# A change to a kernel

A Trainium2 kernel in raw Bass. Each change is traced through the code before it is run; then its result is given, and at the end why.

## The inputs

From the reference program:

~~~python
kernel_name = 'mk_sandwich_d1_jaxref_r4_043234'
_drawn_inputs = setup_inputs
def setup_inputs(seed: int=0):
    np.random.seed(seed)
    _w = jnp.asarray
    def _L0_attn_setup():
        import jax, jax.numpy as jnp
        import numpy as np
        D_MODEL = 256
        N_HEADS = 32
        HEAD_DIM = D_MODEL // N_HEADS
        EPS = 1e-05
        key = jax.random.key(seed)
        ks = jax.random.split(key, 6)
        B, S = (2, 512)
        scale = 1.0 / np.sqrt(D_MODEL)
        return {'x': jax.random.normal(ks[0], (B, S, D_MODEL), dtype=jnp.float32), 'Wqkv_w': jax.random.normal(ks[1], (3 * D_MODEL, D_MODEL), dtype=jnp.float32) * scale, 'Wqkv_b': jax.random.normal(ks[2], (3 * D_MODEL,), dtype=jnp.float32) * 0.01, 'gn_w': jnp.ones((D_MODEL,), dtype=jnp.float32), 'gn_b': jnp.zeros((D_MODEL,), dtype=jnp.float32), 'out_w': jax.random.normal(ks[3], (D_MODEL, D_MODEL), dtype=jnp.float32) * scale, 'out_b': jax.random.normal(ks[4], (D_MODEL,), dtype=jnp.float32) * 0.01}
    _L0_attn_in = _L0_attn_setup()
    def _L0_ffn_setup():
        import jax, jax.numpy as jnp
        import numpy as np
        TOP_K = 2
        def _ffn(x, gw, uw, dw):
            return jax.nn.silu(x @ gw.T) * (x @ uw.T) @ dw.T
        key = jax.random.key(seed)
        ks = jax.random.split(key, 8)
        w = lambda k, shape: jax.random.normal(k, shape, jnp.float32) * 0.02
        return dict(x=jax.random.normal(ks[0], (4, 512, 256), jnp.float32), gate_w=w(ks[1], (8, 256)), expert_gate=w(ks[2], (8, 704, 256)), expert_up=w(ks[3], (8, 704, 256)), expert_down=w(ks[4], (8, 256, 704)), shared_gate=w(ks[5], (704, 256)), shared_up=w(ks[6], (704, 256)), shared_down=w(ks[7], (256, 704)))
    _L0_ffn_in = _L0_ffn_setup()
    _d = {'L0_attn_x': _L0_attn_in['x'], 'L0_attn_Wqkv_w': _L0_attn_in['Wqkv_w'], 'L0_attn_Wqkv_b': _L0_attn_in['Wqkv_b'], 'L0_attn_gn_w': _L0_attn_in['gn_w'], 'L0_attn_gn_b': _L0_attn_in['gn_b'], 'L0_attn_out_w': _L0_attn_in['out_w'], 'L0_attn_out_b': _L0_attn_in['out_b'], 'L0_ffn_gate_w': _L0_ffn_in['gate_w'], 'L0_ffn_expert_gate': _L0_ffn_in['expert_gate'], 'L0_ffn_expert_up': _L0_ffn_in['expert_up'], 'L0_ffn_expert_down': _L0_ffn_in['expert_down'], 'L0_ffn_shared_gate': _L0_ffn_in['shared_gate'], 'L0_ffn_shared_up': _L0_ffn_in['shared_up'], 'L0_ffn_shared_down': _L0_ffn_in['shared_down']}
    _x0 = _d['L0_attn_x']
    _d['L0_attn_x'] = jax.random.normal(jax.random.fold_in(jax.random.key(seed), 1), (8, 512, 256), dtype=_x0.dtype)
    del _x0
    return _d
def setup_inputs(seed=0):
    import zlib
    import numpy as np
    out = dict(_drawn_inputs(seed))
    spreads = {'L0_attn_gn_w': (1.0, 0.2), 'L0_attn_gn_b': (0.0, 0.1)}
    factors = {}
    for name, (base, spread) in spreads.items():
        noise = np.random.default_rng([zlib.crc32(name.encode()), seed]).standard_normal(out[name].shape)
        drawn = base * np.exp(spread * noise) if base else spread * noise
        out[name] = jnp.asarray(drawn.astype(out[name].dtype))
    for name, factor in factors.items():
        out[name] = (out[name] * factor).astype(out[name].dtype)
    return out
~~~

## The kernel

This version passes the check below. Parts that the changes do not touch are left out, as marked.

~~~python
from contextlib import ExitStack
import concourse.bass as bass
from concourse import mybir
F32 = mybir.dt.float32
F16 = mybir.dt.float16
I32 = mybir.dt.int32
BF16 = mybir.dt.bfloat16
ALU = mybir.AluOpType
ACT = mybir.ActivationFunctionType
AX = mybir.AxisListType
P = 128
B, S, D = 8, 512, 256
HD = 8
TOK = B * S
NT = S // P
KD = D // P
E = 8
F = 704
FC = 6
GU = 2 * F
GJ = GU // P
TW = 256
TT = TW // P
NTILE = 2 * TOK // TW + E - 1
NCOL = NTILE * TT
NTB = TOK // P
EPS = 1e-5
X_SCALE = 2.0 ** 11
SLOT_GU = 2 * KD * GU
SLOT_DN = FC * 2 * D
NSLOT = E + 1
NPRE = 7
ORDER = [("ctx",), ("G", 0), ("ctx_out",), ("G", 1), ("channel_stats",), ("H", 0), ("group_mean",), ("G", 2), ("H", 1), ("D", 0),
# ... lines 34 to 40 left out
START = [(-1, "busy", 9), (-1, "ln1_stats"), (-1, "busy", 1), (-1, "ln1_apply"), (-1, "turn1"), (-1, "busy", 8), (-1, "turn1_out"), (-1, "q"), (-1, "q_out"), (-1, "kv", 0),
# ... lines 42 to 49 left out
PE_FIRST, PE_SECOND = tuple(range(B)), (0, B - 1)
def turned_before(b, by_pe):
    n = sum(c < b for c in by_pe)
    return n, b - n
FIRST_HALF = ("ln1_stats", "ln1_apply", "turn1", "turn1_out", "q", "q_out", "kv", "kv_out", "state", "state_out")
PART_B = ((0, B - 1), (B - 1, B))
PART = tuple((NT * lo, NT * hi) for lo, hi in PART_B)
LAST_ORDER = [("ctx",), ("G", 0), ("ctx_out",), ("G", 1), ("channel_stats",), ("H", 0), ("group_mean",), ("H", 1), ("G", 2), ("group_var",),
         ("G", 3), ("H", 2), ("G", 4), ("ctx_norm",), ("H", 3), ("H", 4), ("out",), ("route_probs", 0), ("G", 5), ("lno_stats",),
         ("D", 0), ("G", 6), ("H", 5), ("G", 7), ("D", 1), ("D", 2), ("lno_apply",), ("G", 8), ("route_norm", 0), ("route_top1", 0), ("D", 3), ("H", 6),
         ("x2",), ("H", 7), ("D", 4), ("H", 8), ("D", 5), ("ln2_apply",), ("route_top2", 0), ("H", 9), ("D", 6), ("G", 9), ("D", 7),
         ("turn2",), ("G", 10), ("xhl",), ("H", 10), ("rows2",), ("G", 11), ("D", 8), ("logits",), ("H", 11), ("route_slots", 0), ("D", 9), ("logits_out",),
         ("D", 10), ("route_probs", 1), ("D", 11), ("route_weights", 0), ("route_positions", 0)]
TAIL = [("G", 0), ("H", 0), ("one_lo", 0), ("route_norm", 1), ("G", 1), ("route_top1", 1), ("G", 2), ("H", 1), ("D", 0), ("route_top2", 1), ("G", 3),
        ("H", 2), ("D", 1), ("route_slots", 1), ("one_lo", 1), ("route_weights", 1), ("G", 4), ("H", 3), ("D", 2), ("route_positions", 1), ("one_hi", 0),
        ("G", 5), ("H", 4), ("D", 3), ("one_lo", 2), ("one_lo", 3), ("invert", 0), ("invert", 1), ("G", 6), ("H", 5), ("D", 4), ("one_lo", 4), ("one_lo", 5),
        ("G", 7), ("H", 6), ("D", 5), ("invert", 2), ("invert", 3), ("one_lo", 6), ("one_lo", 7), ("one_hi", 1), ("G", 8), ("H", 7),
        ("invert", 4), ("invert", 5), ("invert", 6), ("invert", 7), ("route_indices", 0), ("D", 6), ("G", 9), ("H", 8), ("D", 7), ("route_counts",), ("G", 10),
        ("H", 9), ("D", 8), ("G", 11), ("H", 10), ("D", 9), ("H", 11), ("D", 10), ("D", 11), ("route_segments",), ("route_order",)]
PREP_AT = ((1, 4, 6, 8, 10, 19, 21, 23, 24, 26), (25, 27, 29, 30, 32, 33, 35, 37, 38, 39))
PREP_STEPS = (("max", 0), ("max", 1), ("max", 2), ("diag", 0), ("spread", 0), ("scale", 0), ("prep", 0), ("prep", 1), ("prep", 2), ("prep", 3))
LATE = {divmod(at, FC): (step[0], s, step[1]) for s in range(NPRE, NSLOT) for at, step in zip(PREP_AT[s - NPRE], PREP_STEPS)}
HOT_AT = (3, 5, 7, 9, 11, 13, 15, 17)
LATE |= {divmod(at, FC): ("one_hi", 0, g) for g, at in enumerate(HOT_AT)}
LATE |= {(0, 2): ("table", 0, 0)}
LATE |= {divmod(HOT_AT[-1] + 3, FC): ("indices", 0, 0)}
INVERT_AT = {divmod(at + 2, FC): g for g, at in enumerate(HOT_AT)}
GROUP = 4
DONE = [min(GROUP * b + 11, NTILE) for b in range(B)]
CTX, GMEAN, GVAR, OUT, TURN1, QU, TURN2, STATE, LOGIT = 0, 2, 3, 4, 6, 8, 14, 16, 17
KV_USES = [10, 11, 12, 13]
BANK = {CTX: 0, CTX + 1: 1, GMEAN: 2, GVAR: 3, OUT: 0, OUT + 1: 1, TURN1: 2, TURN1 + 1: 3, QU: 2, QU + 1: 3,
        10: 0, 11: 1, 12: 2, 13: 3, TURN2: 0, TURN2 + 1: 1, STATE: 2, LOGIT: 3}
USES_FIRST = [TURN1, TURN1 + 1, QU, QU + 1] + KV_USES + [STATE]
USES_SECOND = [CTX, CTX + 1, GMEAN, GVAR, OUT, OUT + 1, TURN2, TURN2 + 1, LOGIT]
TERMS = [(k, hw, hx) for k in range(KD) for hw, hx in ((0, 0), (0, 1), (1, 0))]
USES = {"ctx": (CTX, CTX + 1), "group_mean": (GMEAN,), "group_var": (GVAR,), "out": (OUT, OUT + 1), "turn1": (TURN1, TURN1 + 1), "q": (QU, QU + 1),
        "turn2": (TURN2, TURN2 + 1), "state": (STATE,), "logits": (LOGIT,)}
PROGRAM = [(step[0], step[1:]) for step in START]
PROGRAM += [(b, step) for b in range(1, B - 1) for step in ORDER if b < NPRE or not step[0].startswith("prep")]
PROGRAM += [(B - 1, step) for step in LAST_ORDER]
BANK_USES = [(b, n) for b, step in PROGRAM if not (step[0] == "turn1" and b + 1 not in PE_FIRST or step[0] == "turn2" and b not in PE_SECOND) for n in ((KV_USES[step[1]],) if step[0] == "kv" else USES.get(step[0], ()))]
def build(nc, x_in, gu_in, dn_in, wqkv_in, wout_in, cols_in, out):
    xf = x_in.rearrange("b s d -> (b s) d")
    of = out.rearrange("b s d -> (b s) d")
    with ExitStack() as ctx:
        def sb(name, cols, dt=F32, parts=P):
            return ctx.enter_context(nc.sbuf_tensor(name, [parts, cols], dt))
        def sem(name):
            return ctx.enter_context(nc.semaphore(name))
        xn2_d = nc.dram_tensor("xn2_d", (TOK, D + E), F32, kind="Internal").ap()
        x2_d = nc.dram_tensor("x2_d", (TOK, D), F32, kind="Internal").ap()
        acc_d = nc.dram_tensor("acc_d", (TOK + TT * P, D), F32, kind="Internal").ap()
# ... lines 103 to 119 left out
        NB = 6
# ... lines 121 to 175 left out
        LAST = len(PART) - 1
        def part_of(a, n, per=E):
            return a[:, PART[n][0] * per:PART[n][1] * per]
        OHB = NT
        OHG = NTB // OHB
        STATIC = E * TT
        REST = NCOL - STATIC
# ... lines 183 to 198 left out
        ps = [ctx.enter_context(nc.psum_tensor(f"ps{i}", [P, 512], F32)) for i in range(8)]
# ... lines 200 to 268 left out
        y_stored = sem("y_stored")
        rt_link = sem("rt_link")
        diff_made = sem("diff_made")
        exp_made = sem("exp_made")
        m_made = sem("m_made")
        counted = sem("counted")
        ranked = sem("ranked")
        rank_read = sem("rank_read")
        eid_made = sem("eid_made")
        first_hi_made = sem("first_hi_made")
        rest_hi_made = sem("rest_hi_made")
        onehot_lo_made = sem("onehot_lo_made")
        comb_made = sem("comb_made")
        comb_stored = sem("comb_stored")
        first_used = sem("first_used")
        rest_used = sem("rest_used")
        idx_made = sem("idx_made")
        idxc_made = sem("idxc_made")
        xg_loaded = [sem("xg_loaded0"), sem("xg_loaded1")]
        xt_turned = [sem("xt_turned0"), sem("xt_turned1")]
        idxs_made = sem("idxs_made")
        yw_made = sem("yw_made")
        scattered = sem("scattered")
        x2_loaded = sem("x2_loaded")
        x2_end_loaded = sem("x2_end_loaded")
        acc_loaded = sem("acc_loaded")
        acc_end_loaded = [sem("acc_end_loaded0"), sem("acc_end_loaded1")]
        order_made = sem("order_made")
        order_spread = sem("order_spread")
        last_loaded = sem("last_loaded")
        late_link = sem("late_link")
        mid_link = sem("mid_link")
        end_link = sem("end_link")
        cmb_ve = sem("cmb_ve")
        cmb_rstd = sem("cmb_rstd")
        cmb_nmr = sem("cmb_nmr")
        cmb_norm = sem("cmb_norm")
# ... lines 306 to 309 left out
        def wait(eng, s, value):
            if not (isinstance(value, int) and value <= 0):
                eng.wait_ge(s, value)
        def slot_gu(slot, h, k, j, n=1):
            return wgu[:, bass.ds(slot * SLOT_GU + ((h * KD + k) * GJ + j) * P, n * P)]
        def slot_dn(slot, c, h):
            return wdn[:, bass.ds(slot * SLOT_DN + (h * FC + c) * D, D)]
        def piece_of(slot, h, n):
            if n < KD:
                at = slot * SLOT_GU + (h * KD + n) * GU
                return wgu[:, at:at + GU]
            at = slot * SLOT_DN + (h * FC + (n - KD) * FC // 2) * D
            return wdn[:, at:at + FC // 2 * D]
        def staged(gu, dn, n):
            return gu[:, n * GU:(n + 1) * GU] if n < KD else dn[:, (n - KD) * FC // 2 * D:(n - KD + 1) * FC // 2 * D]
        def scale_of(slot, n, lo=0, hi=P):
            return sc[lo:hi, bass.ds(slot * 4 + n, 1)]
        def x1_ready(eng, b):
            n, m = turned_before(b, PE_FIRST)
            if b in PE_FIRST:
                eng.wait_ge(xq_lo, KD * (n + 1))
            else:
                eng.wait_ge(x1_turned, 16 * NT * (m + 1))
        def x2_count(b):
            n, m = turned_before(b, PE_SECOND)
            return (xhl_made, KD * (n + 1)) if b in PE_SECOND else (x2_turned, 16 * NT * (m + 1))
        def x2_ready(eng, b):
            eng.wait_ge(*x2_count(b))
        def passed(eng):
            eng.sem_inc(wait_passed, 1)
        READ = {LOGIT: (logits_made, 1, 1), STATE: (state_made, 1, 1), GMEAN: (gmean_made, 1, 1), GVAR: (gvar_made, 1, 1)}
# ... lines 341 to 343 left out
        def rank_bank(n):
            return max_ps[:, 2 * P + E * PART[n][0]:2 * P + E * PART[n][1]]
        def inverted(n):
            return (att_ps[1][:, 0:STATIC], att_ps[3][:, 2 * P:2 * P + REST])[n]
        def y_bank(u, tt):
            return y_ps[u][:, tt * D:(tt + 1) * D]
        def att_bank(n):
            return att_ps[BANK[n]]
# ... lines 352 to 364 left out
        def use_done(eng, b, n):
            eng.wait_ge(att_done, BANK_USES.index((b, n)) + 1)
        NG = 4
        block = ctx.enter_context(nc.Block())
        @block.sync
        def _(sp):
            def load_x(b):
                sp.dma_start(xn, xf[bass.ds(b * S, S), :].rearrange("(t p) d -> p t d", p=P)).then_inc(x_loaded, 16)
            load_x(0)
            sp.dma_start(colg[:, 0:KD * E + 12], cols_in).then_inc(gate_loaded, 16)
            sp.dma_start(early, wqkv_in.rearrange("p (k c) -> p k c", k=KD)).then_inc(wqkv_staged, 16)
            sp.dma_start(attw[:, 1536:2048], wout_in).then_inc(setup_loaded, 16)
            def load_stage(s, gu, dn):
                sp.dma_start(gu, gu_in[s]).then_inc(stage_loaded, 16)
                sp.dma_start(dn, dn_in[s]).then_inc(stage_loaded, 16)
            def stage_slot(s):
                sp.wait_ge(prep_lo, s * NG)
                load_stage(s, stg_gu, stg_dn)
            def turn1(b):
                sp.wait_ge(rows1_made, turned_before(b, PE_FIRST)[1] + 1)
                use_done(sp, b - 2, KV_USES[NT - 1])
                for t in range(NT):
                    sp.dma_start_transpose(xq.rearrange("p h k s -> p (h k) s")[:, :, t * P:(t + 1) * P],
                                           rows1[:, t].rearrange("p h d -> p (h d)")).then_inc(x1_turned, 16)
            def turn2(b):
                sp.wait_ge(rows2_made, b + 1)
                if b > 1:
                    sp.wait_ge(gu_done, 2 * FC * (b - 1))
                for t in range(NT):
                    sp.dma_start_transpose(xhl_v[b % 2].rearrange("p h k s -> p (h k) s")[:, :, t * P:(t + 1) * P],
                                           rows2[:, t].rearrange("p h d -> p (h d)")).then_inc(x2_turned, 16)
            def batch(b):
                if b > 0:
                    sp.wait_ge(rows2_made, b)
                    if b - 1 in PE_SECOND:
                        use_done(sp, b - 1, TURN2 + 1)
                sp.dma_start(xres, xf[bass.ds(b * S, S), :].rearrange("(t p) d -> p t d", p=P)).then_inc(xres_loaded, 16)
                if b < B - 1 and b + 1 not in PE_FIRST:
                    turn1(b + 1)
                sp.wait_ge(x2_made, b + 1)
                sp.dma_start(x2_d[bass.ds(b * S, S), :].rearrange("(t p) d -> p t d", p=P), xres).then_inc(x2_stored, 16)
                if not isinstance(b, int) or b > 0:
                    store_shared(2 * b - 2)
                if b in PE_SECOND:
                    sp.wait_ge(rows2_made, b + 1)
                else:
                    turn2(b)
                sp.dma_start(xn2_d[bass.ds(b * S, S), 0:D].rearrange("(t p) d -> p t d", p=P),
                             rows2.rearrange("p t h d -> p t (h d)").bitcast(F32)).then_inc(xn2_stored, 16)
                if not isinstance(b, int) or b < B - 1:
                    if not isinstance(b, int) or b < B - 2:
                        use_done(sp, b, STATE)
                        load_x(b + 2)
                    if b < NPRE:
                        stage_slot(b + 1)
                if not isinstance(b, int) or b > 0:
                    store_shared(2 * b - 1)
            def store_shared(t):
                sp.wait_ge(y_made, (t + 3) * TT)
                sp.dma_start(acc_d[bass.ds(t * TW, TW), :].rearrange("(t p) d -> p t d", p=P),
                             ysb[:, :].rearrange("p (t d) -> p t d", t=TT)).then_inc(y_stored, 16)
            load_stage(0, stg_gu, stg_dn)
# ... lines 427 to 431 left out
            sp.wait_ge(x2_stored, B * 16)
            sp.wait_ge(xn2_stored, B * 16)
            sp.wait_ge(rows2_made, B)
            x2_ready(sp, B - 1)
            def store_comb(n):
                sp.wait_ge(comb_made, n + 1)
                lo, hi = PART[n]
                sp.dma_start(xn2_d[lo * P:hi * P, D:D + E].rearrange("(t p) e -> p t e", p=P),
                             part_of(r_t, n).rearrange("p (t e) -> p t e", e=E)).then_inc(comb_stored, 16)
            store_comb(0)
            store_comb(LAST)
            store_shared(2 * B - 2)
            for s in range(NPRE + 1, E):
                stage_slot(s)
            def batch_rows(src, n):
                return src[n * S:(n + 1) * S, :].rearrange("(p t) d -> p t d", t=NT)
            def turn_x(i):
                r = i % 2
                sp.wait_ge(xg_loaded[r], 16 * (i + 2 - r))
                sp.wait_ge(gu_done, FC * (2 * B - 2 if i < 2 else 2 * B + i - 1))
                for t in range(TT):
                    sp.dma_start_transpose(xt16[:, r].rearrange("p h k s -> p (h k) s")[:, :, t * P:(t + 1) * P],
                                           xg[:, r, t, 0:D].bitcast(F16)).then_inc(xt_turned[r], 16)
            def load_mid(b):
                if b > 0:
                    sp.wait_ge(out_stored, 16 * b)
                sp.dma_start(x2_mid, batch_rows(x2_d, b)).then_inc(x2_loaded, 16)
                sp.wait_ge(scattered, 16 * TT * DONE[b])
                sp.dma_start(y_mid, batch_rows(acc_d, b)).then_inc(acc_loaded, 16)
            def store_mid(b):
                sp.wait_ge(out_made, b + 1)
                sp.dma_start(batch_rows(of, b), x2_mid).then_inc(out_stored, 16)
            for i in range(NTILE):
                if i == 5:
                    sp.wait_ge(rest_used, OHG)
                    sp.dma_start(last_gu, gu_in[E]).then_inc(last_loaded, 16)
                    sp.dma_start(last_dn, dn_in[E]).then_inc(last_loaded, 16)
                turn_x(i)
                if i == 1:
                    store_shared(2 * B - 1)
# ... lines 472 to 488 left out
        def _(pool):
# ... lines 490 to 496 left out
            g.iota(iota_i, pattern=[[1, P]], base=0, channel_multiplier=0).then_inc(link_p, 1)
            pool.wait_ge(link_p, 7)
            g.affine_select(out=ident[:, :], in_=ident[:, :], compare_op=ALU.not_equal, fill=1.0, base=0,
                            pattern=[[-1, P]], channel_multiplier=1).then_inc(const_made, 1)
# ... lines 501 to 503 left out
            g.affine_select(out=m3, in_=m3, compare_op=ALU.is_ge, fill=0.0, base=0,
                            pattern=[[-HD, P // HD], [0, HD]], channel_multiplier=1).then_inc(link_p, 1)
            pool.wait_ge(link_p, 8)
            g.affine_select(out=m3, in_=m3, compare_op=ALU.is_ge, fill=0.0, base=HD - 1,
                            pattern=[[HD, P // HD], [0, HD]], channel_multiplier=-1).then_inc(const_made, 1)
# ... lines 509 to 511 left out
            g.iota(posi[:, E:2 * E], pattern=[[TOK, E]], base=0, channel_multiplier=0).then_inc(link_p, 1)
            pool.wait_ge(link_p, 11)
            g.tensor_copy(tokf[:, :], lohi_i[:, 0:NTB]).then_inc(const_made, 1)
            g.tensor_copy(rev[:, :], posi[:, 0:E]).then_inc(const_made, 1)
            g.tensor_copy(row_i[:, 0:1], lohi_i[:, 0:1]).then_inc(const_made, 1)
            def route_constants():
                g.tensor_copy(expert_at, posi[:, E:2 * E]).then_inc(const_made, 1)
                pool.wait_ge(const_made, 2)
                g.tensor_copy(upper16, upper[:, :]).then_inc(const_made, 1)
            def root(n, b, cols):
                pool.wait_ge(ve_made[n], b + 1)
                g.tensor_tensor(rstd[n][:, 0:cols], ve[n][:, 0:cols], mhalf[:, 0:cols], ALU.pow).then_inc(rstd_made[n], 1)
            def make_pick():
                g.memset(pick_f, 1.0).then_inc(pick_link, 1)
                pool.wait_ge(pick_link, 1)
                g.affine_select(out=pick_f, in_=pick_f, compare_op=ALU.is_ge, fill=0.0, base=0,
                                pattern=[[-3, NB], [0, P]], channel_multiplier=1).then_inc(pick_link, 1)
                pool.wait_ge(pick_link, 2)
                root(LN1, 0, NT)
                pool.wait_ge(xn_made, 1)
                g.affine_select(out=pick_f, in_=pick_f, compare_op=ALU.is_ge, fill=0.0, base=2,
                                pattern=[[3, NB], [0, P]], channel_multiplier=-1).then_inc(pick_link, 1)
                pool.wait_ge(pick_link, 3)
                g.tensor_copy(bias_blocks, pick_f.rearrange("p n m -> p (n m)")).then_inc(pick_made, 1)
            for b, step in PROGRAM:
                if step[0] == "ln1_stats":
                    if b < 0:
                        make_pick()
                    else:
                        root(LN1, b + 1, NT)
                    if b < 0:
                        route_constants()
                if step[0] == "ctx_norm":
                    root(GN, b, KD)
                if step[0] == "lno_stats":
                    root(LNO, b, NT)
                if step[0] == "x2":
                    root(LN2, b, NT)
            pool.wait_ge(idx_made, 2)
            pool.wait_ge(xn2_stored, B * 16)
            pool.wait_ge(comb_stored, 16 * len(PART))
            def gather_x(i, r, first):
                if not first:
                    pool.wait_ge(xt_turned[r], 16 * (i - r))
                    pool.wait_ge(yw_made, i - 1)
                    pool.wait_ge(xg_loaded[r], 16 * (i - r))
                rows = idx[:, i * TT:(i + 1) * TT] if first else idxc[:, 2 * r:2 * r + 2]
                if not first:
                    g.tensor_copy(rows, idx[:, bass.ds(i * TT, TT)]).then_inc(idxc_made, 1)
                    pool.wait_ge(idxc_made, i - 1)
                    passed(pool)
                for t in range(TT):
                    g.indirect_dma_start(xg[:, r, t, :], None, xn2_d[:, :],
                                         bass.IndirectOffsetOnAxis(ap=rows[:, t:t + 1], axis=0)).then_inc(xg_loaded[r], 16)
            def scatter(i, last=False):
                rows = idx_s[:, i * TT:(i + 1) * TT] if last else idxc[:, 4:6]
                pool.wait_ge(y_made, (2 * B + i + 3) * TT)
                wait(pool, scattered, 16 * TT * i)
                if not last:
                    g.tensor_copy(rows, idx_s[:, bass.ds(i * TT, TT)]).then_inc(idxs_made, 1)
                    pool.wait_ge(idxs_made, i + 1)
                    passed(pool)
                for t in range(TT):
                    g.indirect_dma_start(acc_d, bass.IndirectOffsetOnAxis(ap=rows[:, t:t + 1], axis=0), ysb[:, t * D:(t + 1) * D], None,
                                         compute_op=ALU.add).then_inc(scattered, 16)
            def mid_root(b):
                pool.wait_ge(cmb_ve, b + 1)
                g.tensor_tensor(rstd[0][:, :], ve[0][:, :], mhalf[:, :], ALU.pow).then_inc(cmb_rstd, 1)
            gather_x(0, 0, True)
            gather_x(1, 1, True)
            pool.wait_ge(y_stored, 16 * (2 * B + 1))
            pool.wait_ge(spare_rows, 16)
            gather_x(2, 0, False)
            for i in range(E + GROUP):
                if i + 3 == E:
                    pool.wait_ge(idx_made, 4)
                gather_x(i + 3, (i + 1) % 2, False)
                scatter(i)
            with pool.Fori(0, B - 2) as b:
                for j in range(GROUP):
                    i = GROUP * b + E + GROUP + j
# ... lines 593 to 600 left out
            for h in range(2):
                pool.wait_ge(cmb_ve, B + h)
                g.tensor_tensor(rstd[1 + h][:, 0:2], ve[1 + h][:, 0:2], mhalf[:, 0:2], ALU.pow).then_inc(cmb_rstd, 1)
        @block.scalar
        def _(act):
# ... lines 606 to 615 left out
            def weight_hi(lo, hi):
                a.activation(wqkvT[:, 0, :, lo:hi], early[:, :, lo:hi], ACT.Copy, scale=colv[:, 12:13]).then_inc(w_hi_made, 1)
            def gate_up(t, c, slot):
                q = t * FC + c
                act.wait_ge(gu_done, q + 1)
                passed(act)
                if c < FC - 1:
                    a.activation(silu[:, c % 2 * TW:(c % 2 + 1) * TW], gu_ps[c % 2][:, 0:TW], ACT.Silu,
                                 scale=scale_of(slot, 0)).then_inc(silu_made, 1)
                else:
                    a.activation(silu[64:P, TW:2 * TW], gu_ps[1][0:64, 0:TW], ACT.Silu,
                                 scale=scale_of(slot, 0, 0, 64)).then_inc(silu_made, 1)
            def hidden_hi(t, c):
                q = t * FC + c
                act.wait_ge(h_made, q + 3)
                act.wait_ge(dn_done, q + 1)
                h = hf[:, c % 2 * TW:(c % 2 + 1) * TW]
                o = hT[:, c * 2 * TW:c * 2 * TW + TW]
                if c < FC - 1:
                    a.copy(o, h).then_inc(hi_made, 1)
                else:
                    a.copy(o[0:64], h[64:P])
                    a.copy(o[64:P], h[64:P]).then_inc(hi_made, 1)
            def y_out(t, u, slot, routed=None):
                act.wait_ge(dn_done, FC + (t + 1) * FC)
                if routed is None:
                    act.wait_ge(y_stored, 16 * (t + 1))
                else:
                    wait(act, scattered, 16 * TT * routed)
                    act.wait_ge(yw_made, routed + 1)
                passed(act)
                for tt in range(TT):
                    by = scale_of(slot, 2) if routed is None else yw[:, TT * u + tt:TT * u + tt + 1]
                    ins = a.activation(ysb[:, tt * D:(tt + 1) * D], y_bank(u, tt), ACT.Copy, scale=by)
                    ins.then_inc(y_made, 1)
            def ffn_step(kind, n, t0, slot):
                t, c = t0 + n // FC, n % FC
                if kind == "H":
                    gate_up(t, c, slot)
                    if n > 0:
                        hidden_hi(t0 + (n - 1) // FC, (n - 1) % FC)
                    if n == 2 * FC - 1:
                        hidden_hi(t, c)
                elif kind == "D" and c == FC - 1:
                    y_out(t, 0, slot)
            def prep(s, n, gu, dn):
                act.wait_ge(scale_made, s + 1)
                if s == NPRE and n == KD:
                    act.wait_ge(comb_stored, 16 * len(PART))
                wait(act, prep_lo, s * NG)
                a.activation(piece_of(s, 0, n), staged(gu, dn, n), ACT.Copy, scale=pw[:, 4 + n // KD:5 + n // KD]).then_inc(prep_hi, 1)
            def route_probs(n):
                act.wait_ge(diff_made, n + 1)
                a.activation(part_of(r_p, n), part_of(r_t, n), ACT.Exp).then_inc(exp_made, 1)
            for b, step in PROGRAM:
# ... lines 671 to 725 left out
                if kind == "logits_out":
                    use_done(act, b, LOGIT)
                    a.activation(logits[:, bass.ds(b * NT * E, NT * E)], att_bank(LOGIT)[:, 0:NT * E], ACT.Copy, scale=colv[:, 15:16]).then_inc(logits_made, 1)
            for step in TAIL:
                if step[0] in "GDH":
                    ffn_step(step[0], step[1], 2 * B - 2, 0)
            def lay_out(i, c):
                kind, s, n = LATE.get((i, c), ("", 0, 0)) if isinstance(i, int) else ("", 0, 0)
                if kind == "prep":
                    prep(s, n, *((stg_gu, stg_dn) if s < E else (last_gu, last_dn)))
            def mid(b, n, c):
                if b is not None and n == 2 and c >= 2:
                    if c == 2:
                        act.wait_ge(cmb_nmr, b + 1)
                        passed(act)
                    row = y_mid[:, c - 2, :]
                    ins = a.activation(row, row, ACT.Identity, bias=cmb_shift[0][:, c - 2:c - 1], scale=rstd[0][:, c - 2:c - 1])
                    if c == FC - 1:
                        ins.then_inc(cmb_norm, 1)
            def routed(i, r, slot, before, b=None, n=0, out_at=3):
                t = 2 * B + i
                gate_up(t, 0, slot)
                if before is not None:
                    hidden_hi(t - 1, 5)
                lay_out(i, 0)
                for c in range(1, FC):
                    gate_up(t, c, slot)
                    hidden_hi(t, c - 1)
                    lay_out(i, c)
                    if c == out_at and before is not None:
                        if isinstance(i, int) and i == 1:
                            act.wait_ge(y_stored, 16 * (2 * B + 1))
                        y_out(t - 1, 1 - r, before, i - 1)
                    mid(b, n, c)
            def expert_of(i):
                if isinstance(i, int) and i == E:
                    act.wait_ge(eid_made, 1)
                return act.value_load(eid[0:1, bass.ds(i, 1)], min_val=1, max_val=E)
            act.wait_ge(gu_done, FC * 2 * B)
            for i in range(E + GROUP):
# ... lines 766 to 783 left out
        def _(pe):
# ... lines 785 to 788 left out
            def gate_up(t, c, slot, x, x_sem, x_count):
                q = t * FC + c
                if c == 0:
                    pe.wait_ge(x_sem, x_count)
                pe.wait_ge(h_made, q + 1)
                halves = ((c, 0), (5 + c, TW)) if c < FC - 1 else ((GJ - 1, 0),)
                for j, at in halves:
                    o = gu_ps[c % 2][:, at:at + TW]
                    for n, (k, hw, hx) in enumerate(TERMS):
                        ins = te.matmul(o, slot_gu(slot, hw, k, j), x(hx, k), start=(n == 0), stop=(n == len(TERMS) - 1))
                ins.then_inc(gu_done, 1)
# ... lines 800 to 805 left out
                    def h(hl):
                        at = (c * 2 + hl) * TW + tt * P
                        return hT[:, at:at + P]
# ... lines 809 to 813 left out
            def ffn_step(kind, n, t0, b):
                t, c = t0 + n // FC, n % FC
                if kind == "G":
                    u = n // FC
                    if t == 0 and c == 0:
                        pe.wait_ge(prep_lo, NG)
                    gate_up(t, c, 0, lambda h, k: xhl_v[t // 2 % 2][:, h, k, u * TW:(u + 1) * TW], *x2_count(t // 2))
                elif kind == "D":
                    down(t, 0, c, 0)
            def spread(s):
                if s < 0:
                    pe.wait_ge(squares_summed, 2)
                    te.matmul(max_ps[:, 0:2], ones[:, :], mx[:, 0:2], start=True, stop=True).then_inc(max_spread, 1)
                    return
                pe.wait_ge(diag_made, s + 1)
                wait(pe, max_read, s + 1)
                wait(pe, rank_read, ranks_taken[0])
                spreads[0] += 1
                te.matmul(max_ps[:, 0:2 * P], ones16[:, :], diag[:, :], start=True, stop=True).then_inc(max_spread, 1)
            def each(a, n):
                return a.rearrange("p (o e) -> p o e", o=1).to_broadcast([P, n, E])
# ... lines 835 to 848 left out
            def invert(n, g):
                pe.wait_ge(onehot_lo_made, g + 1)
                if n == 0:
                    pe.wait_ge(first_hi_made, 1 if OHB * g < PART[0][1] else 2)
                else:
                    pe.wait_ge(rest_hi_made, g + 1)
                for h in range(OHB):
                    for m in range(2):
                        hi = oh_first[:, m, OHB * g + h, :] if n == 0 else oh_rest[g % 2][:, m, h, :]
                        ins = te.matmul(inverted(n), oh_lo[g][:, m, h, :], hi, start=(g == 0 and h == 0 and m == 0), stop=(g == OHG - 1 and h == OHB - 1 and m == 1))
                ins.then_inc(rest_used if n else first_used, 1)
            def turn(b, n, rows, made, count):
                pe.wait_ge(made, count)
                for k in range(KD):
                    bank_ready(pe, b, n + k)
                    for t in range(NT):
                        ins = te.transpose(att_bank(n + k)[:, t * P:(t + 1) * P], rows[:, t, k * P:(k + 1) * P], ident[:, :])
                    ins.then_inc(att_done, 1)
            def keep_busy(n):
                cols = ones16[:, :].rearrange("p (o m) -> p o m", o=1).to_broadcast([P, 4, P])
                for _ in range(n):
                    te.matmul(gu_ps[1][:, :].rearrange("p (o m) -> p o m", o=4), ones16[:, :], cols, start=True, stop=True)
            for b, step in PROGRAM:
# ... lines 872 to 874 left out
                if kind == "busy":
                    keep_busy(step[1])
                if kind == "ln1_stats" and b < 0:
                    spread(-1)
# ... lines 879 to 886 left out
                if kind == "q":
                    x1_ready(pe, b + 1)
                    if isinstance(b, int) and b < 0:
                        pe.wait_ge(w_lo_made, 1)
                        pe.wait_ge(setup_loaded, 16)
# ... lines 892 to 948 left out
                            ins = te.matmul(att_bank(LOGIT)[:, t * E:(t + 1) * E], xhl_v[b % 2][:, hx, k, t * P:(t + 1) * P], gate16[:, g:g + E],
                                            start=(n == 0), stop=(n == len(TERMS) - 1))
                    ins.then_inc(att_done, 1)
            for step in TAIL:
                kind = step[0]
                if kind in "GDH":
                    ffn_step(kind, step[1], 2 * B - 2, B)
                if kind == "route_slots":
                    ranks(step[1])
                if kind == "route_counts":
                    pe.wait_ge(logits_made, B)
                    for b in range(B):
                        ins = te.matmul(att_ps[3][:, E * b:B * E].rearrange("p (t e) -> p t e", e=E), ones16[:, :], each(bsum16[:, E * b:E * b + E], B - b),
                                        start=(b == 0), stop=(b == B - 1))
                    ins.then_inc(counted, 1)
                if kind == "invert":
                    invert(0, step[1])
            pe.wait_ge(h_made, FC * 2 * B + 1)
            keep_busy(6)
            def routed(i, r, slot, before, later=None):
                t = 2 * B + i
                def gu(c):
                    kind, s, n = LATE.get((i, c), ("", 0, 0)) if isinstance(i, int) else ("", 0, 0)
                    if c == 0 and isinstance(i, int) and i < E:
                        pe.wait_ge(prep_lo, NG * (max(i + 1, NPRE - 1) + 1))
                    gate_up(t, c, slot, lambda h, k: xt16[:, r, h, k, :], xt_turned[r], 16 * (i + 2 - r))
                    if kind == "spread":
                        spread(s)
                    if isinstance(i, int) and (i, c) == (0, 0):
                        pe.wait_ge(order_made, 1)
                        te.matmul(att_ps[2][:, 0:NCOL], ones[:, :], picked, start=True, stop=True).then_inc(order_spread, 1)
                    if isinstance(i, int) and (i, c) in INVERT_AT:
                        invert(1, INVERT_AT[i, c])
                gu(0)
                if before is not None:
                    down(t - 1, 1 - r, 3, before)
                gu(1)
                if before is not None:
                    down(t - 1, 1 - r, 4, before)
                gu(2)
                if before is not None:
                    down(t - 1, 1 - r, 5, before)
                after = later() if later else None
                gu(3)
                down(t, r, 0, slot, 2 if isinstance(i, int) and i == 0 else 1)
                gu(4)
                down(t, r, 1, slot)
                gu(5)
                down(t, r, 2, slot)
                return after
            def expert_of(i):
                if isinstance(i, int) and i == E:
                    pe.wait_ge(eid_made, 1)
                return pe.value_load(eid[0:1, bass.ds(i, 1)], min_val=1, max_val=E)
            slot_before, slot_next = pe.alloc_register("slot_before"), pe.alloc_register("slot_next")
            for i in range(E - 1):
# ... lines 1005 to 1025 left out
        def _(dve):
# ... lines 1027 to 1048 left out
                def bl(ins):
                    ins.then_inc(bias_link, 1)
                    bias_links[0] += 1
                    dve.wait_ge(bias_link, bias_links[0])
# ... lines 1053 to 1064 left out
            def spread_bias():
                dve.wait_ge(pick_made, 1)
                dve.wait_ge(bias_turned, 1)
                blocks = bias_blocks[0:3 * NB].rearrange("p (n m) -> p n m", n=NB)
                rows = max_ps[0:3 * NB, 2 * P:3 * P].rearrange("p (o m) -> p o m", o=1).to_broadcast([3 * NB, NB, P])
                v.tensor_tensor(blocks, rows, blocks, ALU.mult).then_inc(bias_made, 1)
            def weight_lo(n, lo, hi):
                dve.wait_ge(w_hi_made, n + 1)
                v.scalar_tensor_tensor(out=wqkvT[:, 1, :, lo:hi], in0=early[:, :, lo:hi], scalar=colv[:, 12:13], in1=wqkvT[:, 0, :, lo:hi],
                                       op0=ALU.mult, op1=ALU.subtract).then_inc(w_lo_made, 1)
            def gate_halves():
                v.tensor_scalar(gate16[:, 0:KD * E], gateT, colv[:, 14:15], None, ALU.mult).then_inc(gate_made, 1)
                dve.wait_ge(gate_made, 1)
                v.scalar_tensor_tensor(out=gate16[:, KD * E:], in0=gateT, scalar=colv[:, 14:15], in1=gate16[:, 0:KD * E],
                                       op0=ALU.mult, op1=ALU.subtract).then_inc(gate_made, 1)
                dve.wait_ge(setup_loaded, 16)
            links = [0]
            def linked(ins):
                ins.then_inc(link_v, 1)
                links[0] += 1
                dve.wait_ge(link_v, links[0])
            def stats(src, b, n):
                for t in range(NT):
                    ins = v.bn_stats(st6[n][:, 6 * t:6 * t + 6], src(t))
                linked(ins)
                for t in range(NT):
                    ins = v.bn_aggr(mv[n][:, 2 * t:2 * t + 2], st6[n][:, 6 * t:6 * t + 6])
                linked(ins)
                v.tensor_scalar(ve[n][:, :], mv[n].rearrange("p (t s) -> p t s", s=2)[:, :, 1], EPS, None, ALU.add).then_inc(ve_made[n], 1)
            def normalise(rows, n):
                for t in range(NT):
                    ins = v.tensor_scalar(rows[:, t, :], rows[:, t, :], mv[n][:, 2 * t:2 * t + 1], rstd[n][:, t:t + 1], ALU.subtract, ALU.mult)
                return ins
            def gate_up(t, c, slot):
                q = t * FC + c
                dve.wait_ge(silu_made, q + 1)
                dve.wait_ge(lo_made, q + 1)
                lo = 0 if c < FC - 1 else 64
                up = gu_ps[c % 2][:, TW:2 * TW] if c < FC - 1 else gu_ps[1][64:P, 0:TW]
                v.scalar_tensor_tensor(out=hf[lo:P, c % 2 * TW:(c % 2 + 1) * TW], in0=up, scalar=scale_of(slot, 1, lo, P),
                                       in1=silu[lo:P, c % 2 * TW:(c % 2 + 1) * TW], op0=ALU.mult, op1=ALU.mult).then_inc(h_made, 1)
            def hidden_lo(t, c):
                q = t * FC + c
                dve.wait_ge(hi_made, q + 1)
                h = hf[:, c % 2 * TW:(c % 2 + 1) * TW]
                hi = hT[:, c * 2 * TW:c * 2 * TW + TW]
                if c < FC - 1:
                    lo = hT[:, c * 2 * TW + TW:(c + 1) * 2 * TW]
                    v.tensor_tensor(lo, h, hi, ALU.subtract).then_inc(lo_made, 1)
                else:
                    v.tensor_tensor(hi[64:P], h[64:P], hi[64:P], ALU.subtract).then_inc(lo_made, 1)
            def ffn_step(kind, n, t0, slot):
                if kind == "H":
                    gate_up(t0 + n // FC, n % FC, slot)
                    if n > 0:
                        hidden_lo(t0 + (n - 1) // FC, (n - 1) % FC)
                    if n == 2 * FC - 1:
                        hidden_lo(t0 + n // FC, n % FC)
            def prep_max(s, n, gu, dn):
                if s < E:
                    dve.wait_ge(stage_loaded, 32 * (s + 1))
                else:
                    dve.wait_ge(last_loaded, 32)
                part = staged(gu, dn, n) if n < KD else dn
                v.tensor_reduce(mx[:, n:n + 1], part, AX.X, ALU.max, apply_absolute_value=True).then_inc(mx_made, 1)
            def prep_diag(s):
                dve.wait_ge(mx_made, 3 * s + 3)
                dve.wait_ge(max_spread, s + 1)
                v.tensor_scalar(diag[:, 0:P], ident[:, :], mx[:, 0:1], None, ALU.mult).then_inc(diag_half, 1)
                v.tensor_scalar(diag[:, P:2 * P], ident[:, :], mx[:, 2:3], None, ALU.mult)
                dve.wait_ge(diag_half, s + 1)
                v.scalar_tensor_tensor(out=diag[:, 0:P], in0=ident[:, :], scalar=mx[:, 1:2], in1=diag[:, 0:P], op0=ALU.mult, op1=ALU.max).then_inc(diag_made, 1)
# ... lines 1137 to 1149 left out
            def prep(s, n, gu, dn):
                dve.wait_ge(prep_hi, s * NG + n + 1)
                v.scalar_tensor_tensor(out=piece_of(s, 1, n), in0=staged(gu, dn, n), scalar=pw[:, 4 + n // KD:5 + n // KD], in1=piece_of(s, 0, n),
                                       op0=ALU.mult, op1=ALU.subtract).then_inc(prep_lo, 1)
            rlinks = [0]
            def rl(ins):
                ins.then_inc(rt_link, 1)
                rlinks[0] += 1
                dve.wait_ge(rt_link, rlinks[0])
            def te8(a):
                return a.rearrange("p (t e) -> p t e", e=E)
            def by_tile(a):
                return a.rearrange("p (t o) -> p t o", o=1).to_broadcast([P, a.shape[-1], E])
# ... lines 1163 to 1170 left out
                def first_of(dst, top):
                    rl(v.tensor_reduce(top, te8(pr), AX.X, ALU.max))
                    rl(v.tensor_tensor(te8(xx), te8(pr), by_tile(top), ALU.is_equal))
                    rl(v.tensor_tensor(te8(xx), te8(xx), rev_b, ALU.mult))
                    rl(v.tensor_reduce(mr, te8(xx), AX.X, ALU.max))
                    rl(v.tensor_tensor(te8(dst), rev_b, by_tile(mr), ALU.is_equal))
# ... lines 1177 to 1219 left out
                    def both(a):
                        return a.rearrange("p (m t) -> p m t", m=2)[:, :, t0:t1]
# ... lines 1222 to 1226 left out
            def one_hi(dst, lo, hi, c0, c1, made):
                shape = [P, 2, hi - lo, c1 - c0]
                h4 = hif16.rearrange("p (m j o) -> p m j o", m=2, o=1)[:, :, lo:hi, :].to_broadcast(shape)
                c4 = col16[:, c0:c1].rearrange("p (a b c) -> p a b c", a=1, b=1).to_broadcast(shape)
                t4 = tok16[:, lo:hi].rearrange("p (a j o) -> p a j o", a=1, o=1).to_broadcast(shape)
                rl(v.tensor_tensor(dst, h4, c4, ALU.is_equal))
                v.tensor_tensor(dst, dst, t4, ALU.mult).then_inc(made, 1)
            def one_lo(g):
                shape = [P, 2, OHB, P]
                l4 = lo16.rearrange("p (m j o) -> p m j o", m=2, o=1)[:, :, OHB * g:OHB * (g + 1), :].to_broadcast(shape)
                i4 = iota16[:, :].rearrange("p (a b c) -> p a b c", a=1, b=1).to_broadcast(shape)
                v.tensor_tensor(oh_lo[g], l4, i4, ALU.is_equal).then_inc(onehot_lo_made, 1)
# ... lines 1239 to 1331 left out
                    def out_row(t):
                        if t % 2 == 0:
                            use_done(dve, b, OUT + t // 2)
                        return att_bank(OUT + t // 2)[:, t % 2 * D:(t % 2 + 1) * D]
# ... lines 1336 to 1404 left out
            def route_table():
                dve.wait_ge(order_spread, 1)
                c3 = col16.rearrange("p (i h) -> p i h", h=TT)
                for h in range(TT):
                    v.tensor_scalar(c3[:, E:, h], att_ps[2][:, E:NTILE], float(TT), float(h), ALU.mult, ALU.add)
                rl(v.tensor_scalar(eid[:, :], att_ps[2][:, NTILE:NCOL], 1.0, float(E), ALU.add, ALU.min))
                dve.sem_inc(eid_made, 1)
            late_links = [0]
            def ll(ins):
                ins.then_inc(late_link, 1)
                late_links[0] += 1
                dve.wait_ge(late_link, late_links[0])
            def lay_out(i, c):
                kind, s, n = LATE.get((i, c), ("", 0, 0)) if isinstance(i, int) else ("", 0, 0)
                stage = (stg_gu, stg_dn) if s < E else (last_gu, last_dn)
                if kind == "max":
# ... lines 1421 to 1425 left out
                if kind == "prep":
                    prep(s, n, *stage)
                if kind == "table":
                    route_table()
                if kind == "one_hi":
# ... lines 1431 to 1434 left out
            def ml(ins, b, n):
                ins.then_inc(mid_link, 1)
                dve.wait_ge(mid_link, 2 * b + n)
                passed(dve)
            def row_stats(rows, at, lo, hi):
                for t in range(lo, hi):
                    ins = v.bn_stats(st6[at][:, 6 * t:6 * t + 6], rows[:, t, :])
                return ins
            def row_means(at, n):
                for t in range(n):
                    ins = v.bn_aggr(mv[at][:, 2 * t:2 * t + 2], st6[at][:, 6 * t:6 * t + 6])
                return ins
            def row_var(at, n):
                v.tensor_scalar(ve[at][:, 0:n], mv[at].rearrange("p (t s) -> p t s", s=2)[:, 0:n, 1], EPS, None, ALU.add).then_inc(cmb_ve, 1)
            def row_shift(at, n):
                v.scalar_tensor_tensor(out=cmb_shift[at][:, 0:n], in0=mv[at].rearrange("p (t s) -> p t s", s=2)[:, 0:n, 0], scalar=-1.0,
                                       in1=rstd[at][:, 0:n], op0=ALU.mult, op1=ALU.mult).then_inc(cmb_nmr, 1)
# ... lines 1452 to 1477 left out
            def routed(i, r, slot, before, b=None, n=0):
                t = 2 * B + i
                gate_up(t, 0, slot)
                dve.wait_ge(y_made, (t + 1) * TT)
                passed(dve)
                v.tensor_scalar(yw[:, TT * r:TT * (r + 1)], xg[:, r, :, bass.ds(slot + (D - 1), 1)].rearrange("p t o -> p (t o)"), scale_of(slot, 2), None,
                                ALU.mult).then_inc(yw_made, 1)
                if before:
                    hidden_lo(t - 1, 5)
                lay_out(i, 0)
                for c in range(1, FC):
                    gate_up(t, c, slot)
                    hidden_lo(t, c - 1)
                    lay_out(i, c)
                    mid(b, n, c)
            def expert_of(i):
                return dve.value_load(eid[0:1, bass.ds(i, 1)], min_val=1, max_val=E)
            for i in range(E + GROUP):
                routed(i, i % 2, i + 1 if i < E else expert_of(i), i > 0)
# ... lines 1497 to 1508 left out
            def el(ins):
                ins.then_inc(end_link, 1)
                end_links[0] += 1
                dve.wait_ge(end_link, end_links[0])
# ... lines 1513 to 1525 left out
def _laid_out(inputs):
    import numpy as _np
    def f32(name):
        return _np.asarray(inputs[name])
    def gate_up(g, u):
        g, u = (w.T.reshape(KD, P, F) for w in (g, u))
        n5 = 5 * P
        w = _np.concatenate([g[:, :, :n5], u[:, :, :n5], g[:, :, n5:], u[:, :, n5:]], axis=2)
        return w.transpose(1, 0, 2).reshape(P, KD * GU)
    def down(d):
        w = d.T
        w = _np.concatenate([w, w[5 * P:]], axis=0)
        return w.reshape(FC, P, D).transpose(1, 0, 2).reshape(P, FC * D)
    def by_partition(w):
        return w.T.reshape(KD, P, -1).transpose(1, 0, 2).reshape(P, -1)
# ... lines 1541 to 1553 left out
def kernel(**inputs):
# ... lines 1555 to 1559 left out
    for name, a in _laid_out(inputs).items():
        a = _np.ascontiguousarray(a)
        arrays[f"in_{name}"] = a
        args.append(nc.dram_tensor(f"in_{name}", a.shape, mybir.dt.from_np(a.dtype), kind="ExternalInput").ap())
    args.append(nc.dram_tensor("out_x", (B, S, D), F32, kind="ExternalOutput").ap())
# ... lines 1565 to 1568 left out
~~~

## The check

Each version is built for the chip and then run in the instruction-level simulator with its race detector on. The run must end, and the outputs must be finite and agree with the reference within bounds. A version can fail by a data race, a semaphore race, a deadlock, NaN or inf, wrong values, a read of memory that it has not written, or a refusal by the build. The simulator fills memory that was never written with NaN and refuses most reads of bytes that still belong to an earlier tile. The race detector takes semaphore waits and drains, with what follows from them, as order. Queue order serves between TensorE's matmuls and transposes, except in the row-tile case below; on another engine it does not order a compute instruction's write after an earlier compute instruction's read, whatever the distance. It also counts as data races, when nothing orders them, two engines on one PSUM bank and 32-partition quadrant, reads included; two matmuls from different row tiles of one tiling mode into one bank and quadrant; and two Pool instructions in which different Q7 cores both read or both write the same 16 partitions, the cores being counted from each operand's start partition. A wait on an engine's compute instruction covers its earlier compute instructions. Most reads of SBUF or PSUM bytes last written under another tensor's name are refused, padding included.

## Change 1, to the kernel above

~~~diff
--- before.py
+++ after.py
@@ -69,9 +69,9 @@
 PREP_AT = ((1, 4, 6, 8, 10, 19, 21, 23, 24, 26), (25, 27, 29, 30, 32, 33, 35, 37, 38, 39))
 PREP_STEPS = (("max", 0), ("max", 1), ("max", 2), ("diag", 0), ("spread", 0), ("scale", 0), ("prep", 0), ("prep", 1), ("prep", 2), ("prep", 3))
 LATE = {divmod(at, FC): (step[0], s, step[1]) for s in range(NPRE, NSLOT) for at, step in zip(PREP_AT[s - NPRE], PREP_STEPS)}
-HOT_AT = (3, 5, 7, 9, 11, 13, 15, 17)
+HOT_AT = (5, 7, 9, 11, 12, 13, 15, 17)
 LATE |= {divmod(at, FC): ("one_hi", 0, g) for g, at in enumerate(HOT_AT)}
-LATE |= {(0, 2): ("table", 0, 0)}
+LATE |= {(0, 4): ("table", 0, 0)}
 LATE |= {divmod(HOT_AT[-1] + 3, FC): ("indices", 0, 0)}
 INVERT_AT = {divmod(at + 2, FC): g for g, at in enumerate(HOT_AT)}
 GROUP = 4
@@ -284,7 +284,7 @@
         rest_used = sem("rest_used")
         idx_made = sem("idx_made")
         idxc_made = sem("idxc_made")
-        xg_loaded = [sem("xg_loaded0"), sem("xg_loaded1")]
+        xg_loaded = [[sem("xg_loaded00"), sem("xg_loaded01")], [sem("xg_loaded10"), sem("xg_loaded11")]]
         xt_turned = [sem("xt_turned0"), sem("xt_turned1")]
         idxs_made = sem("idxs_made")
         yw_made = sem("yw_made")
@@ -447,9 +447,9 @@
                 return src[n * S:(n + 1) * S, :].rearrange("(p t) d -> p t d", t=NT)
             def turn_x(i):
                 r = i % 2
-                sp.wait_ge(xg_loaded[r], 16 * (i + 2 - r))
                 sp.wait_ge(gu_done, FC * (2 * B - 2 if i < 2 else 2 * B + i - 1))
                 for t in range(TT):
+                    sp.wait_ge(xg_loaded[r][t], 8 * (i + 2 - r))
                     sp.dma_start_transpose(xt16[:, r].rearrange("p h k s -> p (h k) s")[:, :, t * P:(t + 1) * P],
                                            xg[:, r, t, 0:D].bitcast(F16)).then_inc(xt_turned[r], 16)
             def load_mid(b):
@@ -554,7 +554,8 @@
                 if not first:
                     pool.wait_ge(xt_turned[r], 16 * (i - r))
                     pool.wait_ge(yw_made, i - 1)
-                    pool.wait_ge(xg_loaded[r], 16 * (i - r))
+                    for t in range(TT):
+                        pool.wait_ge(xg_loaded[r][t], 8 * (i - r))
                 rows = idx[:, i * TT:(i + 1) * TT] if first else idxc[:, 2 * r:2 * r + 2]
                 if not first:
                     g.tensor_copy(rows, idx[:, bass.ds(i * TT, TT)]).then_inc(idxc_made, 1)
@@ -562,7 +563,7 @@
                     passed(pool)
                 for t in range(TT):
                     g.indirect_dma_start(xg[:, r, t, :], None, xn2_d[:, :],
-                                         bass.IndirectOffsetOnAxis(ap=rows[:, t:t + 1], axis=0)).then_inc(xg_loaded[r], 16)
+                                         bass.IndirectOffsetOnAxis(ap=rows[:, t:t + 1], axis=0)).then_inc(xg_loaded[r][t], 16)
             def scatter(i, last=False):
                 rows = idx_s[:, i * TT:(i + 1) * TT] if last else idxc[:, 4:6]
                 pool.wait_ge(y_made, (2 * B + i + 3) * TT)
@@ -964,7 +965,7 @@
                 if kind == "invert":
                     invert(0, step[1])
             pe.wait_ge(h_made, FC * 2 * B + 1)
-            keep_busy(6)
+            keep_busy(4)
             def routed(i, r, slot, before, later=None):
                 t = 2 * B + i
                 def gu(c):
@@ -974,7 +975,7 @@
                     gate_up(t, c, slot, lambda h, k: xt16[:, r, h, k, :], xt_turned[r], 16 * (i + 2 - r))
                     if kind == "spread":
                         spread(s)
-                    if isinstance(i, int) and (i, c) == (0, 0):
+                    if isinstance(i, int) and (i, c) == (0, 2):
                         pe.wait_ge(order_made, 1)
                         te.matmul(att_ps[2][:, 0:NCOL], ones[:, :], picked, start=True, stop=True).then_inc(order_spread, 1)
                     if isinstance(i, int) and (i, c) in INVERT_AT:
~~~

### Trace

1. The diff, hunk by hunk:
   - `HOT_AT` becomes (5, 7, 9, 11, 12, 13, 15, 17). It places `one_hi`, and through `INVERT_AT` the inverts of `inverted(1)`. It touches `oh_rest`, `rest_hi_made`, `rest_used`.
   - The LATE key for `("table", 0, 0)` moves from (0, 2) to (0, 4). It touches `col16`, `eid`, `att_ps[2]`, `order_spread`, `eid_made`.
   - `xg_loaded` becomes a 2 by 2 list of semaphores, by ring slot r and half t.
   - `turn_x` waits inside its t loop with `8 * (i + 2 - r)`.
   - `gather_x` waits on both halves with `8 * (i - r)`.
   - The gather increments `xg_loaded[r][t]` by 16.
   - `keep_busy(6)` becomes `keep_busy(4)`, on `gu_ps[1]`.
   - The PE matmul of `picked` into `att_ps[2][:, 0:NCOL]` moves from (0, 0) to (0, 2).

2. The gather semaphores. Does each count still mean that a gather landed? `gather_x(0)` gives `xg_loaded[0][0]` and `[0][1]` 16 each. `turn_x(0)` waits 8*(0+2-0) = 16. For i = 1, r = 1: 8*(1+2-1) = 16. For i = 2, r = 0: 32, after the second gather into that slot. A middle trip i = 7, r = 1: 8*8 = 64, and gathers 1, 3, 5, 7 give 4*16 = 64. The last, i = NTILE - 1 = 38, r = 0: 8*40 = 320, and gathers 0, 2, ..., 38 are 20 of them, 320. The Trainium skill's DMA page says a DMA has landed only at the full 16 and warns about two DMAs in flight on one semaphore. Here the pool waits `8 * (i - r)` before the next gather into r, so one DMA at a time is in flight on each semaphore. The counts agree.

3. Could DVE read the weight columns of `xg` before half 1 lands? `routed` reads `xg[:, r, :, ...]` after `gate_up(t, 0, slot)`, which waits `silu_made`. That follows `gu_done`, which follows PE's wait `xt_turned[r]` at 16*(i+2-r). For i = 0 that is 32, both transposes, and the second was issued only after `xg_loaded[0][1]` reached 16. The order holds. Two extra semaphores are a small growth; the total is not formable from the printed lines.

4. `turn_x` now waits `gu_done` first and the gather next, both before the transpose that writes `xt16`. The write-after-read cover on `xt16` is unchanged, since the `gu_done` wait still precedes every transpose.

5. `keep_busy(4)` issues two fewer dummy matmuls with `start=True, stop=True` on `gu_ps[1]`. They increment nothing, so no count moves, and `pe.wait_ge(h_made, FC * 2 * B + 1)` still stands in front.

6. The `picked` matmul at (0, 2). PE makes `order_spread` after `gate_up` of chunk 2 in tile 0. DVE's `route_table` waits `order_spread` 1 and, at (0, 4), comes after DVE's work on chunk 4. PE's chunk 4 does not depend on `route_table`. No cycle appears. In the old layout DVE needed it at (0, 2), so the new distance is comparable.

7. The one-hot order. `col16` entries from E on are written by `route_table` at position 4, before the first `one_hi` at 5. Inverts come at positions 7, 9, 11, 13, 14, 15, 17, 19. With `oh_rest[g % 2]`, `one_hi` 4 at 12 needs invert 2 at 11. `one_hi` 5 at 13 needs invert 3, which PE issues right after its own chunk 13 matmuls, and those need no `one_hi` 5. `one_hi` 6 at 15 needs invert 4 at 14. The exact guard is in the left-out part of `lay_out`, but the positions admit no circle. `indices` stays at 20.

8. LATE is a dictionary, so do the new keys collide with the prep keys? For s = NPRE = 7 the positions are `PREP_AT[0]` = 1, 4, 6, 8, 10, 19, 21, 23, 24, 26, paired with max 0, max 1, max 2, diag, spread, scale, prep 0 to 3. For s = 8 they are 25, 27, 29, 30, 32, 33, 35, 37, 38, 39. New hot positions 5, 7, 9, 11, 12, 13, 15, 17 meet none of them, and neither does 20. The table key (0, 4) is divmod(4, 6), position 4, which held `("max", 7, 1)`. `LATE |= {(0, 4): ("table", 0, 0)}` replaces the value. The old key (0, 2) was position 2 and free.

9. What the replaced step did: `prep_max(7, 1, ...)` ends in `v.tensor_reduce(mx[:, n:n + 1], ...).then_inc(mx_made, 1)`. It runs once per max step. Slots 0 to 6 give 7*3 = 21. Slot 7 now gives only max 0 at position 1 and max 2 at position 6, so `mx_made` reaches 23.

10. Who waits on it? At position 8, (1, 2), comes `("diag", 7, 0)`. `prep_diag(7)` begins `dve.wait_ge(mx_made, 3 * s + 3)`, that is 24. Could a later increment supply the missing one? The next max steps are those of slot 8 at 25, 27 and 29, on the same DVE stream, behind this wait. Dispatch from `lay_out` to the two helpers lies in left-out lines 1421 to 1425, and early prep steps are partly left out. The printed threshold of three per slot matches one increment for each of three max steps, with no surplus visible.

11. The consequence: DVE stops at tile 1, chunk 2. `h_made` stops rising, so PE stops in a later `gate_up` at `pe.wait_ge(h_made, q + 1)`, ACT stops at `gu_done`, and `diag_made` 8 never arrives for `spread(7)`. Neither SP nor pool increments `mx_made`. All streams wait for ever.

12. Weighing: the semaphore split, the moved matmul and the one-hot spacing hold. The lost max step blocks DVE on every schedule, before slot 7's scale could give a wrong value. The forecast is a deadlock at `prep_diag(7)`, with `mx_made` at 23 against 24.

Verdict before the run: it deadlocks (chance of passing: 3 in 100).

### Result

The version deadlocked.

~~~text
DeadlockException: Deadlock detected!
simulate(): machine quiescent with 5 timeline(s) still parked — deadlock:
  Core 0: DVE waits for an instruction of its own.
  The program has branches, so an instruction said to be still to come may never run.
  Core 0: DVE is stuck at I-14340 (EventSemaphore, just before kernel.py:1134): mx_made (Sem158) is 23 and must be >= 24. DVE I-14499 (TensorReduce, kernel.py:1130) would add 1, but comes 94 instructions after this wait, on the same engine; 2 more instructions would add to it.
  Core 0: ACT is stuck at I-2275 (EventSemaphore, just before kernel.py:636): h_made (Sem169) is 107 and must be >= 108. DVE I-14347 (TensorScalarPtr, kernel.py:1105) would add 1, but comes 5 instructions after I-14340, where DVE is stuck; 104 more instructions would add to it.
  Core 0: PE is stuck at I-6616 (EventSemaphore, just before kernel.py:833): diag_made (Sem161) is 7 and must be >= 8. DVE I-14344 (TensorScalarPtr, kernel.py:1137) would add 1, but comes 3 instructions after I-14340, where DVE is stuck; 1 more instruction would add to it.
  Core 0: SP is stuck at I-227 (EventSemaphore, just before kernel.py:453): gu_done (Sem167) is 107 and must be >= 108. PE I-6631 (Matmult, kernel.py:799) would add 1, but comes 13 instructions after I-6616, where PE is stuck; 102 more instructions would add to it.
  ... the rest is left out
~~~

## Trying a fix

Steps 8 to 10 found it: the table key (0, 4) displaced ("max", 7, 1), so mx_made is 23 where prep_diag(7) needs 24. A repair needs a free key between the picked matmul at (0, 2) and one_hi at position 5; (0, 3) is one.

~~~diff
--- before.py
+++ after.py
@@ -72,5 +72,5 @@
 HOT_AT = (5, 7, 9, 11, 12, 13, 15, 17)
 LATE |= {divmod(at, FC): ("one_hi", 0, g) for g, at in enumerate(HOT_AT)}
-LATE |= {(0, 4): ("table", 0, 0)}
+LATE |= {(0, 3): ("table", 0, 0)}
 LATE |= {divmod(HOT_AT[-1] + 3, FC): ("indices", 0, 0)}
 INVERT_AT = {divmod(at + 2, FC): g for g, at in enumerate(HOT_AT)}
~~~

Position 3 lies in neither PREP_AT nor the new HOT_AT, so the displaced ("max", 7, 1) of slot 7 returns and mx_made reaches 24. PE issues the picked matmul after chunk 2 without needing route_table, so order_spread can arrive. The remaining risk is a fault beyond position 8 that the deadlock hid, in the tighter oh_rest spacing or the split gather semaphores inside the left-out loop lines. The printed counts speak against both. Chance of passing: 88 in 100.

The patched version passed the check.

The run confirms that slot 7's lost step was the fault and that nothing behind it fails the check; it was not run on a chip. The patch cures it and gives up one chunk of the table's delay. "A repair needs a free key between" (0, 2) and position 5 is too narrow: (0, 2) itself is free, and PE issues `picked` there without waiting for `route_table`. No run tested that key, or any other hunk, alone.

## Why change 1 failed

The deciding rule comes from the code: `|=` on a dictionary keeps one value per key, while `prep_diag` counts three increments per slot. The kernel before the change kept the table at (0, 2), a position that `PREP_AT` does not use. A chip would hang too, since the program lacks the increment. The Trainium skill's page on debugging hangs lists unsatisfiable semaphore waits as a cause.

The trace in hindsight. The forecast was right, and by the real cause; steps 8 to 10 decided it. Step 11 is false in two places. "PE stops in a later `gate_up`": PE's `h_made` waits up to tile 1, chunk 4 were met, and it parked right after that chunk in `spread(7)`, before the chunk 5 wait. "ACT stops at `gu_done`": ACT parked on `h_made`, and SP is the one at `gu_done`. The count of 21 for slots 0 to 6 rested partly on left-out early steps; the reported 23 confirms the total. The semaphore split, the `picked` matmul at (0, 2) and the one-hot spacing, found sound in steps 2, 6 and 7, also stand in the patched version, which passed. The table at (0, 4) without the collision was not run.

To carry over. When a step moves to another key of a schedule dictionary built by successive `|=`, compute every other key with `divmod` and look for a collision. Then recount any semaphore whose wait assumes the displaced step.
